# A change to a kernel

A Trainium2 kernel in Tile. Each change is traced through the code before it is run; then its result is given, and at the end why.

## The kernel

This version passes the check below.

~~~python
import heapq
from contextlib import ExitStack
import concourse.bass as bass
import concourse.tile as tile
from concourse import bass_isa, mybir
from concourse._compat import with_exitstack
from concourse.masks import make_identity
F32 = mybir.dt.float32
BF16 = mybir.dt.bfloat16
U32 = mybir.dt.uint32
AF = mybir.ActivationFunctionType
ALU = mybir.AluOpType
AX = mybir.AxisListType
P = 128
C = 256
NK = C // P
TOK = 4096
NT = TOK // P
CH = 4
NCHUNK = NT // CH
CW = CH * P
G = 32
GC = C // G
ROW = 64
CODES = 1024
CK = 32
HEADS = 4
DH = 32
URGENT = 3000
LAGR = 0.03
LAG2 = 0.2
LAG3 = 0.68
@with_exitstack
def kernel_body(
    ctx: ExitStack,
    tc: tile.TileContext,
    x, xT, emb, emb_rows, wf, bf, wg, bg, wh, bh,
    w1, b1, w2, b2, w3, b3,
    w_qkv, w_out, b_out, gamma, beta,
    out,
):
    nc = tc.nc
    nb = x.shape[0]
    ctx.enter_context(nc.allow_non_contiguous_dma(reason="small weight vectors"))
    const = ctx.enter_context(tc.tile_pool(name="const", bufs=1))
    xa = ctx.enter_context(tc.tile_pool(name="xa", bufs=8))
    xb = ctx.enter_context(tc.tile_pool(name="xb", bufs=5))
    s1p = ctx.enter_context(tc.tile_pool(name="s1p", bufs=2))
    s2p = ctx.enter_context(tc.tile_pool(name="s2p", bufs=1))
    s3p = ctx.enter_context(tc.tile_pool(name="s3p", bufs=2))
    wts = ctx.enter_context(tc.tile_pool(name="wts", bufs=1))
    small = ctx.enter_context(tc.tile_pool(name="small", bufs=2))
    dram = ctx.enter_context(tc.tile_pool(name="dram", bufs=2, space=bass.MemoryType.DRAM))
    ps_m = ctx.enter_context(tc.tile_pool(name="ps_m", bufs=4, space=bass.MemoryType.PSUM))
    ps_w = ctx.enter_context(tc.tile_pool(name="ps_w", bufs=2, space=bass.MemoryType.PSUM))
    def bank(name):
        return ps_m.tile([P, 512], F32, tag="pm", name=name)
    def wide(name):
        return ps_w.tile([P, 1024], F32, tag="pw", name=name)
    ident = const.tile([P, P], F32, name="ident")
    make_identity(nc, ident)
    def blocks(name, size, value):
        t = const.tile([P, P], F32, name=name)
        nc.gpsimd.memset(t, value)
        v = t.rearrange("p (g c) -> p g c", c=size)
        n = P // size
        nc.gpsimd.affine_select(
            out=v, in_=v, compare_op=ALU.is_ge, fill=0.0, base=0,
            pattern=[[-size, n], [0, size]], channel_multiplier=1,
        )
        nc.gpsimd.affine_select(
            out=v, in_=v, compare_op=ALU.is_ge, fill=0.0, base=size - 1,
            pattern=[[size, n], [0, size]], channel_multiplier=-1,
        )
        return t
    gmat = blocks("gmat", GC, 1.0 / GC)
    ngmat = const.tile([P, P], F32, name="ngmat")
    nc.vector.tensor_scalar(ngmat, gmat, -1.0, None, ALU.mult)
    dmat = const.tile([P, P], F32, name="dmat")
    nc.vector.tensor_tensor(dmat, ident, gmat, ALU.subtract)
    hmask = blocks("hmask", DH, 1.0)
    neg_mat = s1p.tile([P, P], F32, tag="t4", name="neg_mat", bufs=5)
    nc.vector.memset(neg_mat, -1.0)
    neg32 = const.tile([P, 32], F32, name="neg32")
    nc.vector.memset(neg32, -1.0)
    half = const.tile([P, 1], F32, name="half")
    nc.vector.memset(half, 0.5)
    mhalf = const.tile([P, 4], F32, name="mhalf")
    nc.vector.memset(mhalf, -0.5)
    eps5 = const.tile([P, 1], F32, name="eps5")
    nc.vector.memset(eps5, 1e-5)
    PARTS = 3
    ones3 = const.tile([P, P], BF16, name="ones3")
    nc.gpsimd.memset(ones3, 0.0)
    nc.gpsimd.memset(ones3[0:PARTS, :], 1.0)
    below = const.tile([P, PARTS - 1], F32, name="below")
    nc.gpsimd.memset(below, 1.0)
    nc.gpsimd.affine_select(
        out=below, in_=below, compare_op=ALU.is_ge, fill=0.0, base=-1,
        pattern=[[-1, PARTS - 1]], channel_multiplier=1,
    )
    def row_tile(name):
        t = const.tile([P, 2, C], BF16, name=name)
        nc.gpsimd.memset(t, 0.0)
        return t
    h_row, qv_row, x_row = row_tile("h_row"), row_tile("qv_row"), row_tile("x_row")
    def put_row(dst, v, weight, tag, plus=None):
        v3 = small.tile([P, NK, PARTS], F32, tag="v3", name=f"v3_{tag}")
        nc.scalar.copy(v3, v.unsqueeze(2).to_broadcast([P, NK, PARTS]))
        pb = bank(f"prow_{tag}")
        weight(pb[:PARTS, :C], v3, plus)
        row = small.tile([PARTS, C], F32, tag="prow", name=f"row_{tag}", bufs=1)
        nc.scalar.copy(row, pb[:PARTS, :C])
        for n in range(PARTS - 1):
            top = small.tile([PARTS, C], BF16, tag="ptop", name=f"top_{tag}_{n}", bufs=1)
            nc.gpsimd.tensor_copy(top, row)
            off = small.tile([PARTS, C], F32, tag="poff", name=f"off_{tag}_{n}", bufs=1)
            nc.gpsimd.tensor_tensor(off, top, below[0:PARTS, n : n + 1].to_broadcast([PARTS, C]), ALU.mult)
            nc.gpsimd.tensor_tensor(row, row, off, ALU.subtract)
        nc.gpsimd.tensor_copy(dst[0:PARTS, :, :], row.unsqueeze(1).to_broadcast([PARTS, 2, C]))
    def by_weight(w):
        def make(out, v3, plus):
            for k in range(NK):
                nc.tensor.matmul(
                    out, lhsT=v3[:, k, :], rhs=w[:, k, :], start=(k == 0), stop=(plus is None and k == NK - 1),
                    skip_group_check=True,
                )
            for k in range(NK if plus is not None else 0):
                nc.tensor.matmul(
                    out[:, k * P : (k + 1) * P], lhsT=plus[:, k, :], rhs=ident, start=False, stop=(k == NK - 1),
                    skip_group_check=True,
                )
        return make
    def by_identity(out, v3, plus):
        for k in range(NK):
            nc.tensor.matmul(out[:, k * P : (k + 1) * P], lhsT=v3[:, k, :], rhs=ident, start=True, stop=True)
    e_raw = s2p.tile([P, NK, CODES], F32, tag="x0b", name="e_raw", bufs=2)
    nc.sync.dma_start(out=e_raw, in_=emb.rearrange("(k p) n -> p k n", p=P))
    e2 = const.tile([P, NK, CODES], F32, name="e2")
    nc.scalar.mul(e2, e_raw, 2.0)
    e_sq = s2p.tile([P, NK, CODES], F32, tag="x2b", name="e_sq", bufs=2)
    nc.vector.tensor_tensor(e_sq, e_raw, e_raw, ALU.mult)
    ne2 = const.tile([P, CODES], F32, name="ne2")
    for hf in range(2):
        pe = bank(f"pe_{hf}")
        for k in range(NK):
            nc.tensor.matmul(
                pe, lhsT=neg_mat, rhs=e_sq[:, k, hf * 512 : (hf + 1) * 512],
                start=(k == 0), stop=(k == NK - 1),
            )
        nc.scalar.copy(ne2[:, hf * 512 : (hf + 1) * 512], pe)
    def load_wfg(t):
        nc.sync.dma_start(out=t[:, :, 0:CK], in_=wf.rearrange("(k p) n -> p k n", p=P))
        nc.sync.dma_start(out=t[:, :, CK : 2 * CK], in_=wg.rearrange("(k p) n -> p k n", p=P))
    w_src = w_qkv.rearrange("(k p) (s n) -> p k s n", p=P, s=3)
    gam = s3p.tile([P, C], F32, tag="v2", name="gam", bufs=5)
    nc.scalar.dma_start(out=gam, in_=gamma.rearrange("(o n) -> o n", o=1).to_broadcast([P, C]))
    def centred(src, name):
        t = const.tile([P, 2, C], F32, name=name)
        nc.scalar.dma_start(out=t[:, 0, :], in_=src)
        m = small.tile([P, 1], F32, tag="cen", name=f"cen_{name}")
        nc.vector.tensor_reduce(m, t[:, 0, :], AX.X, ALU.add)
        nc.vector.tensor_scalar(m, m, -1.0 / C, None, ALU.mult)
        nc.vector.tensor_scalar(t[:, 0, :], t[:, 0, :], m, None, ALU.add)
        nc.vector.tensor_tensor(t[:, 1, :], t[:, 0, :], gam, ALU.mult)
        return t
    wo2 = centred(w_out, "wo2")
    bo2 = centred(b_out.rearrange("(o n) -> o n", o=1).to_broadcast([P, C]), "bo2")
    nc.vector.tensor_scalar(bo2, bo2, float(DH ** 0.5 / HEADS), None, ALU.mult)
    bfg = const.tile([P, 1], F32, name="bfg")
    for n, v in enumerate((bf, bf, bg, bg)):
        nc.scalar.dma_start(out=bfg[n * CK : (n + 1) * CK, :], in_=v.rearrange("(n o) -> n o", o=1))
    bh3 = const.tile([P, NK, PARTS], F32, name="bh3")
    for n in range(PARTS):
        nc.scalar.dma_start(out=bh3[:, :, n], in_=bh.rearrange("(k p) -> p k", p=P))
    one = const.tile([P, 1], F32, name="one")
    nc.vector.memset(one, 1.0)
    bet = const.tile([P, NK], F32, name="bet")
    nc.scalar.dma_start(out=bet, in_=beta.rearrange("(k p) -> p k", p=P))
    wrow_raw = const.tile([P, NK, 4], F32, name="wrow_raw")
    for n, w in enumerate((w1, w2, w3)):
        nc.scalar.dma_start(out=wrow_raw[:, :, n : n + 1], in_=w.rearrange("(k p o) -> p k o", p=P, o=1))
    wrow_n = const.tile([P, NK, P], F32, name="wrow_n")
    nc.vector.memset(wrow_n, 0.0)
    brow = const.tile([P, 1], F32, name="brow")
    nc.vector.memset(brow, 0.0)
    for n, bias in enumerate((b1, b2, b3)):
        for j in range(4):
            col = 32 * j + n
            nc.scalar.dma_start(out=brow[col : col + 1, :], in_=bias.rearrange("(n o) -> n o", o=1))
    attn = []
    for n in range(2):
        t = const.tile([P, CH, P], F32, name=f"attn_{n}")
        nc.vector.memset(t, 0.0)
        attn.append(t)
    m8s = []
    for n in range(4):
        t = const.tile([P, 8], F32, name=f"m8_{n}")
        nc.vector.memset(t, 3.0e38)
        m8s.append(t)
    def stats_tile(name):
        return small.tile([P, NK, NCHUNK, 6], F32, tag="gn_st", name=name, bufs=3)
    def chunk_stats(st, xt, ch):
        for k in range(NK):
            nc.vector.bn_stats(st[:, k, ch, :], xt[:, k, :])
    def gn_finish(st, kind, b):
        tag = f"{kind}_{b}"
        mv = small.tile([P, NK, 2], F32, tag="gn_mv", name=f"mv_{tag}")
        for k in range(NK):
            nc.vector.bn_aggr(mv[:, k, :], st[:, k, :, :].rearrange("p c s -> p (c s)"))
        mean = mv[:, :, 0]
        pg = bank(f"pg_{tag}")
        nc.tensor.matmul(pg[:, 0:NK], lhsT=dmat, rhs=mean, start=True, stop=True)
        nc.tensor.matmul(pg[:, NK : 2 * NK], lhsT=ngmat, rhs=mean, start=True, stop=True)
        d2 = small.tile([P, NK], F32, tag="gn_d", name=f"d_{tag}")
        nc.scalar.activation(d2, pg[:, 0:NK], AF.Square)
        pv = bank(f"pv_{tag}")
        nc.tensor.matmul(pv[:, 0:NK], lhsT=gmat, rhs=mv[:, :, 1], start=True, stop=False)
        nc.tensor.matmul(pv[:, 0:NK], lhsT=gmat, rhs=d2, start=False, stop=True)
        scale = small.tile([P, NK], F32, tag=f"gn_s{kind}", name=f"s_{tag}", bufs=3)
        nc.scalar.activation(scale, pv[:, 0:NK], AF.Identity, bias=eps5)
        nmean = small.tile([P, NK], F32, tag=f"gn_nm{kind}", name=f"nm_{tag}", bufs=3)
        nc.scalar.copy(nmean, pg[:, NK : 2 * NK])
        nc.gpsimd.tensor_tensor(scale, scale, mhalf[:, 0:NK], ALU.pow)
        nbias = small.tile([P, NK], F32, tag=f"gn_nb{kind}", name=f"nb_{tag}", bufs=3)
        nc.gpsimd.tensor_tensor(nbias, nmean, scale, ALU.mult)
        return scale, nmean, nbias
    def scaled(t, scale, engine):
        for k in range(NK):
            v = t[:, k]
            if engine is nc.scalar:
                nc.scalar.activation(v, v, AF.Copy, scale=scale[:, k : k + 1])
            else:
                engine.tensor_scalar(v, v, scale[:, k : k + 1], None, ALU.mult)
    norm0 = {}
    def stats0(b):
        tag = f"s0_{b}"
        st = stats_tile(f"st_{tag}")
        src = xT[b].rearrange("(k p) n -> p k n", p=P)
        for ch in range(NCHUNK):
            xt = xb.tile([P, NK, CW], F32, tag="xb", name=f"xs_{tag}_{ch}")
            nc.sync.dma_start(out=xt, in_=src[:, :, ch * CW : (ch + 1) * CW])
            chunk_stats(st, xt, ch)
            yield 1.5
        with tc.high_priority(offset=URGENT):
            norm0[b] = gn_finish(st, "n0", b)
        yield 2
    x2_d, norm2 = {}, {}
    def stage1(b):
        tag = f"s1_{b}"
        scale, _, nbias = norm0.pop(b)
        src = xT[b].rearrange("(k p) n -> p k n", p=P)
        tok = x[b].rearrange("(t p) c -> p t c", p=P)
        xt, xc, xn, nx2, pxt = {}, {}, {}, {}, {}
        def load(ch):
            xt[ch] = xa.tile([P, NK, CW], F32, tag="xa", name=f"xt_{tag}_{ch}")
            nc.sync.dma_start(out=xt[ch], in_=src[:, :, ch * CW : (ch + 1) * CW])
        def tokens(ch):
            xc[ch] = s1p.tile([P, CH, C], F32, tag="xc", name=f"xc_{tag}_{ch}")
            nc.sync.dma_start(out=xc[ch], in_=tok[:, ch * CH : (ch + 1) * CH, :])
        def norm(ch):
            xn[ch] = s1p.tile([P, NK, CW], F32, tag="xn", name=f"xn_{tag}_{ch}")
            sq = s1p.tile([P, NK, CW], F32, tag="t4", name=f"sq_{tag}_{ch}", bufs=5)
            for k in range(NK):
                nc.scalar.activation(
                    xn[ch][:, k, :], xt[ch][:, k, :], AF.Identity, bias=nbias[:, k : k + 1], scale=scale[:, k : k + 1]
                )
                nc.scalar.activation(
                    sq[:, k, :], xt[ch][:, k, :], AF.Square, bias=nbias[:, k : k + 1], scale=scale[:, k : k + 1]
                )
            px = bank(f"px_{tag}_{ch}")
            for t in range(CH):
                for k in range(NK):
                    nc.tensor.matmul(
                        px[32 * t : 32 * t + 32, :P], lhsT=neg32, rhs=sq[:, k, t * P : (t + 1) * P],
                        start=(k == 0), stop=(k == NK - 1),
                    )
            xrow = small.tile([P, P], F32, tag="xrow", name=f"xrow_{tag}_{ch}", bufs=1)
            nc.scalar.copy(xrow, px[:, :P])
            pxt[ch] = bank(f"pxt_{tag}_{ch}")
            nc.tensor.transpose(pxt[ch][:, :P], xrow, ident)
        def norm_rows(ch):
            px = pxt.pop(ch)
            nx2[ch] = small.tile([P, CH], F32, tag="x2", name=f"nx2_{tag}_{ch}")
            nc.vector.tensor_copy(nx2[ch], px[:, :P].rearrange("p (t n) -> p t n", n=32)[:, :, 0])
        st1 = stats_tile(f"st1_{tag}")
        def back(ch):
            for k in range(NK):
                pt = bank(f"pt_{tag}_{ch}_{k}")
                for t in range(CH):
                    nc.tensor.transpose(
                        pt[:, t * P : (t + 1) * P], xc[ch][:, t, k * P : (k + 1) * P], ident
                    )
                nc.scalar.copy(xt[ch][:, k, :], pt)
            chunk_stats(st1, xt[ch], ch)
        load(0)
        load(1)
        norm(0)
        norm_rows(0)
        tokens(0)
        wfg_n = wts.tile([P, NK, 2 * CK], F32, tag="wfg_n", name=f"wfg_{tag}")
        load_wfg(wfg_n)
        wh_n = wts.tile([P, NK, C], F32, tag="wh_n", name=f"wh_{tag}")
        nc.sync.dma_start(out=wh_n, in_=wh.rearrange("(k p) n -> p k n", p=P))
        yield 4
        for ch in range(NCHUNK):
            for t in range(CH):
                T = ch * CH + t
                nn = s1p.tile([P, CODES], F32, tag="t4", name=f"nn_{tag}_{T}", bufs=5)
                nc.scalar.activation(nn, ne2, AF.Identity, bias=nx2[ch][:, t : t + 1])
                pd = wide(f"pd_{tag}_{T}")
                for hf in range(2):
                    cols = slice(hf * 512, (hf + 1) * 512)
                    for k in range(NK):
                        nc.tensor.matmul(
                            pd[:, cols], lhsT=xn[ch][:, k, t * P : (t + 1) * P], rhs=e2[:, k, cols],
                            start=(k == 0), stop=(k == NK - 1),
                        )
                nd = s1p.tile([P, CODES], F32, tag="t4", name=f"nd_{tag}_{T}", bufs=5)
                m8 = m8s[T % 4]
                nc.vector.tensor_tensor_reduce(
                    out=nd, in0=pd, in1=nn, scale=1.0, scalar=-3.0e38, op0=ALU.add, op1=ALU.max,
                    accum_out=m8[:, 0:1],
                )
                i8 = small.tile([P, 8], U32, tag="i8", name=f"i8_{tag}_{T}", bufs=4)
                nc.vector.max_index(i8, m8, nd)
                nc.gpsimd.indirect_dma_start(
                    out=xc[ch][:, t, :], out_offset=None,
                    in_=emb_rows, in_offset=bass.IndirectOffsetOnAxis(ap=i8[:, 0:1], axis=0),
                    compute_op=ALU.add,
                )
                yield 4
                if t == 1:
                    if ch + 2 < NCHUNK:
                        load(ch + 2)
                    if ch + 1 < NCHUNK:
                        norm(ch + 1)
                        yield 2
                if t == 2:
                    if ch + 1 < NCHUNK:
                        norm_rows(ch + 1)
                    if ch > 0:
                        back(ch - 1)
                        yield 2
                    if ch + 1 < NCHUNK:
                        tokens(ch + 1)
        back(NCHUNK - 1)
        yield 3
        with tc.high_priority(offset=URGENT):
            scale, nmean, _ = gn_finish(st1, "n1", b)
            scaled(wfg_n, scale, nc.scalar)
            scaled(wh_n, scale, nc.vector)
            pb = bank(f"pb_{tag}")
            for n in range(4):
                for k in range(NK):
                    nc.tensor.matmul(
                        pb[n * CK : (n + 1) * CK, 0:1], lhsT=wfg_n[:, k, (n // 2) * CK : (n // 2 + 1) * CK],
                        rhs=nmean[:, k : k + 1], start=(k == 0), stop=(k == NK - 1),
                    )
            bfg_n = small.tile([P, 1], F32, tag="bfg_n", name=f"bfg_{tag}")
            nc.scalar.activation(bfg_n, pb[:, 0:1], AF.Identity, bias=bfg)
            put_row(h_row, nmean, by_weight(wh_n), f"h_{tag}", plus=bh3)
        yield 5
        hs = {}
        st2 = stats_tile(f"st2_{tag}")
        def attend(ch):
            X = xt[ch]
            pfg = bank(f"pfg_{tag}_{ch}")
            HW = CW // 2
            for k in range(NK):
                for n in range(4):
                    nc.tensor.matmul(
                        pfg[n * CK : (n + 1) * CK, :HW], lhsT=wfg_n[:, k, (n // 2) * CK : (n // 2 + 1) * CK],
                        rhs=X[:, k, (n % 2) * HW : (n % 2 + 1) * HW], start=(k == 0), stop=(k == NK - 1),
                    )
            fg = s1p.tile([2 * CK, 2, HW], F32, tag="t4", name=f"fg_{tag}_{ch}", bufs=5)
            for n in range(2):
                part = slice(2 * n * CK, 2 * (n + 1) * CK)
                nc.scalar.activation(fg[:, n, :], pfg[part, :HW], AF.Identity, bias=bfg_n[part, :])
            ph = wide(f"ph_{tag}_{ch}").rearrange("p (t c) -> p t c", c=C)
            for t in range(CH):
                for k in range(NK):
                    nc.tensor.matmul(
                        ph[:, t, :], lhsT=X[:, k, t * P : (t + 1) * P], rhs=wh_n[:, k, :],
                        start=(t % 2 == 0 and k == 0), stop=False, skip_group_check=True,
                    )
                if t % 2 == 1:
                    nc.tensor.matmul(
                        ph[:, t - 1 : t + 1, :], lhsT=ones3, rhs=h_row, start=False, stop=True, skip_group_check=True
                    )
            hs[ch] = s1p.tile([P, CH, C], F32, tag="xn", name=f"h_{tag}_{ch}")
            nc.scalar.copy(hs[ch], ph)
            at = attn[ch % 2]
            for n in range(2):
                psc = bank(f"psc_{tag}_{ch}_{n}").rearrange("p (t i) -> p t i", i=P)
                part = slice(n * CK, (n + 1) * CK)
                for t in range(2):
                    cols = slice(t * P, (t + 1) * P)
                    nc.tensor.matmul(psc[:, t, :], lhsT=fg[part, 1, cols], rhs=fg[part, 0, cols], start=True, stop=True)
                for r in range(2):
                    rows = slice(r * ROW, (r + 1) * ROW)
                    nc.scalar.activation(at[rows, 2 * n : 2 * n + 2, rows], psc[rows, 0:2, rows], AF.Tanh, scale=0.5)
            for r in range(2):
                rows = slice(r * ROW, (r + 1) * ROW)
                nc.scalar.activation(at[rows, :, rows], at[rows, :, rows], AF.Identity, scale=0.5, bias=half[rows, :])
        x2_d[b] = []
        def mix(ch):
            at = attn[ch % 2]
            po = wide(f"po_{tag}_{ch}").rearrange("p (k n) -> p k n", k=NK)
            for t in range(CH):
                for k in range(NK):
                    nc.tensor.matmul(
                        po[:, k, t * P : (t + 1) * P], lhsT=hs[ch][:, t, k * P : (k + 1) * P], rhs=at[:, t, :],
                        start=True, stop=True,
                    )
            nc.vector.tensor_tensor(xt[ch], po, xt[ch], ALU.add)
            chunk_stats(st2, xt[ch], ch)
            d = dram.tile([P, NK, CW], F32, tag=f"x2_{ch}", name=f"x2_{tag}_{ch}", bufs=4)
            nc.sync.dma_start(out=d, in_=xt[ch])
            x2_d[b].append(d)
        attend(0)
        yield 6
        for ch in range(NCHUNK):
            if ch + 1 < NCHUNK:
                attend(ch + 1)
                yield 6
            mix(ch)
            yield 4
        with tc.high_priority(offset=URGENT):
            norm2[b] = gn_finish(st2, "n2", b)
        yield 2
    gates_d, rows_d = {}, {}
    def rows2(b):
        tag = f"r2_{b}"
        scale, nmean, _ = norm2[b]
        with tc.high_priority(offset=URGENT):
            pb = bank(f"pbr_{tag}")
            for k in range(NK):
                nc.scalar.activation(
                    wrow_n[:, k, :].rearrange("p (j n) -> p j n", n=32)[:, :, 0:3],
                    wrow_raw[:, k : k + 1, 0:3].to_broadcast([P, 4, 3]), AF.Copy, scale=scale[:, k : k + 1],
                )
            for k in range(NK):
                nc.tensor.matmul(
                    pb[:, 0:1], lhsT=wrow_n[:, k, :], rhs=nmean[:, k : k + 1], start=(k == 0), stop=(k == NK - 1)
                )
            brow_n = small.tile([P, 1], F32, tag="brow_n", name=f"brow_{tag}")
            nc.scalar.activation(brow_n, pb[:, 0:1], AF.Identity, bias=brow)
        x01 = small.tile([P, NT, 2], F32, tag="x01", name=f"x01_{tag}", bufs=3)
        rd = dram.tile([3, 2, 4, CW], F32, tag="rows", name=f"rows_{tag}", bufs=3)
        for h in range(2):
            pr = bank(f"pr_{tag}_{h}")
            for j in range(4):
                xt = xb.tile([P, NK, CW], F32, tag="xb", name=f"xr_{tag}_{h}_{j}")
                nc.sync.dma_start(out=xt, in_=x2_d[b][4 * h + j])
                part = slice(32 * j, 32 * j + 32)
                for k in range(NK):
                    nc.tensor.matmul(
                        pr[part, :], lhsT=wrow_n[:, k, part], rhs=xt[:, k, :], start=(k == 0), stop=(k == NK - 1)
                    )
            rows = s1p.tile([P, CW], F32, tag="t4", name=f"rows_{tag}_{h}", bufs=5)
            nc.scalar.activation(rows, pr, AF.Identity, bias=brow_n)
            for n in range(3):
                for j in range(4):
                    nc.sync.dma_start(out=rd[n : n + 1, h, j, :], in_=rows[32 * j + n : 32 * j + n + 1, :])
            pt = bank(f"prt_{tag}_{h}")
            for t in range(CH):
                nc.tensor.transpose(pt[:, t * P : (t + 1) * P], rows[:, t * P : (t + 1) * P], ident)
            nc.vector.tensor_copy(
                x01[:, 16 * h : 16 * h + 16, :].rearrange("p (j t) n -> p j t n", t=CH),
                pt.rearrange("p (t j n) -> p j t n", j=4, n=32)[:, :, :, 0:2],
            )
            yield 4
        rows_d[b] = x01, rd
    def stage2(b):
        tag = f"s2_{b}"
        HT = TOK // 2
        x01, rd = rows_d.pop(b)
        ext = small.tile([P, 2], F32, tag="ext", name=f"ext_{tag}", bufs=1)
        nc.vector.tensor_reduce(ext[:, 0:1], x01[:, :, 0], AX.X, ALU.max)
        nc.vector.tensor_reduce(ext[:, 1:2], x01[:, :, 0], AX.X, ALU.min, negate=True)
        ab = small.tile([P, 2], F32, tag="ab", name=f"ab_{tag}", bufs=1)
        nc.gpsimd.partition_all_reduce(ab, ext, P, bass_isa.ReduceOp.max)
        nmax = small.tile([P, NT], F32, tag="nmax", name=f"nmax_{tag}", bufs=1)
        nc.vector.tensor_scalar(nmax, x01[:, :, 1], ab[:, 0:1], -1.0, ALU.mult, ALU.mult)
        nc.vector.scalar_tensor_tensor(nmax, x01[:, :, 1], ab[:, 1:2], nmax, op0=ALU.mult, op1=ALU.min)
        den = small.tile([P, 2, NT], F32, tag="den", name=f"den_{tag}", bufs=1)
        num = small.tile([P, 2, NT], F32, tag="num", name=f"num_{tag}", bufs=1)
        halves = []
        for h in range(2):
            x0b = s2p.tile([P, HT], F32, tag="x0b", name=f"x0b_{tag}_{h}", bufs=2)
            x2b = s2p.tile([P, HT], F32, tag="x2b", name=f"x2b_{tag}_{h}", bufs=2)
            for dst, n in ((x0b, 0), (x2b, 2)):
                nc.sync.dma_start(
                    out=dst, in_=rd[n : n + 1, h, :, :].rearrange("o j n -> o (j n)").to_broadcast([P, HT])
                )
            halves.append((x0b, x2b))
        yield 2
        for h, (x0b, x2b) in enumerate(halves):
            for T in range(NT):
                ex = s2p.tile([P, HT], F32, tag="ex", name=f"ex_{tag}_{h}_{T}", bufs=2)
                nc.scalar.activation(
                    ex, x0b, AF.Exp, bias=nmax[:, T : T + 1], scale=x01[:, T, 1:2], accum_out=den[:, h, T : T + 1]
                )
                nc.vector.tensor_tensor_reduce(
                    out=ex, in0=ex, in1=x2b, scale=1.0, scalar=0.0, op0=ALU.mult, op1=ALU.add,
                    accum_out=num[:, h, T : T + 1],
                )
                yield 2.4
        gate = small.tile([P, NT], F32, tag="gate", name=f"gate_{tag}", bufs=1)
        nc.vector.tensor_tensor(gate, den[:, 0, :], den[:, 1, :], ALU.add)
        nc.vector.reciprocal(gate, gate)
        nsum = small.tile([P, NT], F32, tag="nsum", name=f"nsum_{tag}", bufs=1)
        nc.vector.tensor_tensor(nsum, num[:, 0, :], num[:, 1, :], ALU.add)
        nc.vector.tensor_tensor(gate, gate, nsum, ALU.mult)
        nc.scalar.activation(gate, gate, AF.Exp, scale=-1.0)
        nc.vector.tensor_scalar(gate, gate, 1.0, None, ALU.add)
        nc.vector.reciprocal(gate, gate)
        pg = bank(f"pgt_{tag}")
        nc.tensor.transpose(pg[:NT, :P], gate, ident)
        grow = small.tile([NT, P], F32, tag="grow", name=f"grow_{tag}")
        nc.vector.tensor_copy(grow, pg[:NT, :P])
        gd = dram.tile([NT, P], F32, tag="gate", name=f"gd_{tag}")
        nc.sync.dma_start(out=gd, in_=grow)
        gates_d[b] = gd
        yield 4
    def stage3(b):
        tag = f"s3_{b}"
        dst = out[b].rearrange("(t p) c -> p t c", p=P)
        scale, nmean, _ = norm2.pop(b)
        gd, x2 = gates_d.pop(b), x2_d.pop(b)
        st3 = stats_tile(f"st3_{tag}")
        x3 = []
        wk_n = wts.tile([P, NK, P], F32, tag="wk_n", name=f"wk_{tag}")
        nc.sync.dma_start(out=wk_n, in_=w_src[:, :, 1, :])
        wqv_n = wts.tile([P, NK, 2 * P], F32, tag="wqv_n", name=f"wqv_{tag}")
        nc.sync.dma_start(out=wqv_n[:, :, 0:P], in_=w_src[:, :, 0, :])
        nc.sync.dma_start(out=wqv_n[:, :, P:], in_=w_src[:, :, 2, :])
        xm = small.tile([P, NK], F32, tag="xm", name=f"xm_{tag}")
        nc.gpsimd.tensor_tensor(xm, bet, nmean, ALU.subtract)
        put_row(x_row, xm, by_identity, f"x_{tag}")
        for ch in range(NCHUNK):
            xt = xb.tile([P, NK, CW], F32, tag="xb", name=f"xg_{tag}_{ch}")
            nc.sync.dma_start(out=xt, in_=x2[ch])
            gb = s3p.tile([P, CW], F32, tag="gb", name=f"gb_{tag}_{ch}")
            nc.sync.dma_start(
                out=gb,
                in_=gd[ch * CH : (ch + 1) * CH, :].rearrange("t p -> (t p)").rearrange("(o n) -> o n", o=1)
                .to_broadcast([P, CW]),
            )
            u = s3p.tile([P, NK, CW], F32, tag="u4", name=f"u_{tag}_{ch}")
            for k in range(NK):
                nc.scalar.activation(u[:, k, :], gb, AF.Identity, bias=one, scale=scale[:, k : k + 1])
                nc.vector.scalar_tensor_tensor(
                    xt[:, k, :], xt[:, k, :], nmean[:, k : k + 1], u[:, k, :], op0=ALU.add, op1=ALU.mult
                )
            chunk_stats(st3, xt, ch)
            d = dram.tile([P, NK, CW], F32, tag=f"x3_{ch}", name=f"x3_{tag}_{ch}")
            nc.sync.dma_start(out=d, in_=xt)
            x3.append(d)
            yield 4
        with tc.high_priority(offset=URGENT):
            scale, nmean, _ = gn_finish(st3, "n3", b)
            scaled(wk_n, scale, nc.scalar)
            scaled(wqv_n, scale, nc.vector)
            put_row(qv_row, nmean, by_weight(wqv_n), f"qv_{tag}")
        yield 4
        nkm = small.tile([P, NCHUNK], F32, tag="nkm", name=f"nkm_{tag}")
        ks = small.tile([P, NCHUNK], F32, tag="ks", name=f"ks_{tag}")
        al = small.tile([P, NCHUNK], F32, tag="al", name=f"al_{tag}")
        ksum = small.tile([P, 1], F32, tag="ksum", name=f"ksum_{tag}")
        ctxa = wts.tile([P, P], F32, tag="ctxa", name=f"ctx_{tag}")
        qvs, qTs = {}, []
        def queries(ch):
            qv = qvs.pop(ch)
            pq = bank(f"pq_{tag}_{ch}")
            for t in range(CH):
                nc.tensor.transpose(pq[:, t * P : (t + 1) * P], qv[:, t, 0, :], ident)
            qT = s3p.tile([P, CW], F32, tag="v2", name=f"qT_{tag}_{ch}", bufs=5)
            nc.scalar.activation(qT, pq, AF.Copy, scale=float(DH ** -0.5))
            qd_ = dram.tile([P, CW], F32, tag=f"qT_{ch}", name=f"qd_{tag}_{ch}")
            nc.sync.dma_start(out=qd_, in_=qT)
            qTs.append(qd_)
        for ch in range(NCHUNK):
            xt = xb.tile([P, NK, CW], F32, tag="xb", name=f"xk_{tag}_{ch}")
            nc.sync.dma_start(out=xt, in_=x3[ch])
            pk = bank(f"pk_{tag}_{ch}")
            for k in range(NK):
                nc.tensor.matmul(pk, lhsT=wk_n[:, k, :], rhs=xt[:, k, :], start=(k == 0), stop=(k == NK - 1))
            now = nkm[:, ch : ch + 1]
            nc.vector.tensor_reduce(now, pk, AX.X, ALU.max, negate=True)
            if ch > 0:
                last = nkm[:, ch - 1 : ch]
                nc.gpsimd.tensor_scalar(now, now, last, None, ALU.min)
                nc.scalar.activation(al[:, ch : ch + 1], last, AF.Exp, scale=-1.0, bias=now)
            kx = s3p.tile([P, CW], F32, tag="v2", name=f"kx_{tag}_{ch}", bufs=5)
            nc.scalar.activation(kx, pk, AF.Exp, bias=now, accum_out=ks[:, ch : ch + 1])
            if ch > 0:
                nc.gpsimd.tensor_tensor(ksum, ksum, al[:, ch : ch + 1], ALU.mult)
                nc.gpsimd.tensor_tensor(ksum, ksum, ks[:, ch : ch + 1], ALU.add)
            else:
                nc.gpsimd.tensor_copy(ksum, ks[:, 0:1])
            qv = s3p.tile([P, CH, 2, P], F32, tag="u4", name=f"qv_{tag}_{ch}")
            qvs[ch] = qv
            for pr in range(CH // 2):
                pqv = bank(f"pqv_{tag}_{ch}_{pr}").rearrange("p (j n) -> p j n", j=2)
                for j in range(2):
                    t = 2 * pr + j
                    for k in range(NK):
                        nc.tensor.matmul(
                            pqv[:, j, :], lhsT=xt[:, k, t * P : (t + 1) * P], rhs=wqv_n[:, k, :],
                            start=(j == 0 and k == 0), stop=False, skip_group_check=True,
                        )
                nc.tensor.matmul(pqv, lhsT=ones3, rhs=qv_row, start=False, stop=True, skip_group_check=True)
                nc.scalar.copy(qv[:, 2 * pr : 2 * pr + 2, :, :].rearrange("p j s n -> p j (s n)"), pqv)
            pkt = bank(f"pkt_{tag}_{ch}")
            for t in range(CH):
                nc.tensor.transpose(pkt[:, t * P : (t + 1) * P], kx[:, t * P : (t + 1) * P], ident)
            ek = s3p.tile([P, CH, P], F32, tag="v2", name=f"ek_{tag}_{ch}", bufs=5)
            nc.scalar.copy(ek.rearrange("p t d -> p (t d)"), pkt)
            yield 5
            if ch > 0:
                queries(ch - 1)
            q4 = qv[:, :, 0, :].rearrange("p t (h d) -> p t h d", d=DH)
            qm = small.tile([P, CH, HEADS], F32, tag="qm", name=f"qm_{tag}_{ch}")
            nc.vector.tensor_reduce(qm, q4, AX.X, ALU.max)
            nc.gpsimd.tensor_tensor(q4, q4, qm.unsqueeze(3).to_broadcast([P, CH, HEADS, DH]), ALU.subtract)
            nc.scalar.activation(qv[:, :, 0, :], qv[:, :, 0, :], AF.Exp)
            qd = small.tile([P, CH, HEADS], F32, tag="qd", name=f"qd_{tag}_{ch}")
            nc.vector.tensor_reduce(qd, q4, AX.X, ALU.add)
            nc.vector.reciprocal(qd, qd)
            nc.gpsimd.tensor_tensor(q4, q4, qd.unsqueeze(3).to_broadcast([P, CH, HEADS, DH]), ALU.mult)
            pc = bank(f"pc_{tag}_{ch}")
            for t in range(CH):
                nc.tensor.matmul(pc[:, :P], lhsT=ek[:, t, :], rhs=qv[:, t, 1, :], start=(t == 0), stop=(t == CH - 1))
            if ch > 0:
                nc.vector.scalar_tensor_tensor(
                    ctxa, ctxa, al[:, ch : ch + 1], pc[:, :P], op0=ALU.mult, op1=ALU.add
                )
            else:
                nc.vector.tensor_copy(ctxa, pc[:, :P])
            yield 5
        queries(NCHUNK - 1)
        rk = small.tile([P, 1], F32, tag="rk", name=f"rk_{tag}")
        nc.vector.reciprocal(rk, ksum)
        with tc.high_priority(offset=URGENT):
            pt = bank(f"pct_{tag}")
            nc.tensor.transpose(pt[:, :P], ctxa, ident)
            ctx_bd = wts.tile([P, P], F32, tag="ctx_bd", name=f"ctxbd_{tag}")
            nc.vector.tensor_tensor(ctx_bd, pt[:, :P], hmask, ALU.mult)
            pw = bank(f"pw_{tag}")
            nc.tensor.matmul(pw, lhsT=ctx_bd, rhs=wo2, start=True, stop=True)
            wctx = wts.tile([P, 2, C], F32, tag="wctx", name=f"wctx_{tag}")
            nc.vector.scalar_tensor_tensor(
                wctx, pw.rearrange("p (s c) -> p s c", s=2), rk, bo2, op0=ALU.mult, op1=ALU.add
            )
        yield 4
        for ch in range(NCHUNK):
            xt = xb.tile([P, NK, CW], F32, tag="xb", name=f"xo_{tag}_{ch}")
            nc.sync.dma_start(out=xt, in_=x3[ch])
            qT = s3p.tile([P, CW], F32, tag="qo", name=f"qo_{tag}_{ch}")
            nc.sync.dma_start(out=qT, in_=qTs[ch])
            y = s3p.tile([P, CH, C], F32, tag="u4", name=f"y_{tag}_{ch}")
            for pr in range(2):
                ss = small.tile([P, 2], F32, tag="ln_ss", name=f"lss_{tag}_{ch}_{pr}")
                pos = []
                for j in range(2):
                    t = 2 * pr + j
                    po = bank(f"po_{tag}_{ch}_{t}").rearrange("p (s c) -> p s c", s=2)
                    nc.tensor.matmul(po, lhsT=qT[:, t * P : (t + 1) * P], rhs=wctx, start=True, stop=True)
                    nc.scalar.activation(po[:, 0, :], po[:, 0, :], AF.Square, accum_out=ss[:, j : j + 1])
                    pos.append(po)
                rs = small.tile([P, 2], F32, tag="ln_rs", name=f"lrs_{tag}_{ch}_{pr}")
                nc.gpsimd.tensor_scalar(rs, ss, 1.0 / C, 1e-3, ALU.mult, ALU.add)
                nc.gpsimd.tensor_tensor(rs, rs, mhalf[:, 0:2], ALU.pow)
                px = bank(f"pxo_{tag}_{ch}_{pr}").rearrange("p (j c) -> p j c", c=C)
                for j in range(2):
                    t = 2 * pr + j
                    for k in range(NK):
                        nc.tensor.matmul(
                            px[:, j, k * P : (k + 1) * P], lhsT=xt[:, k, t * P : (t + 1) * P], rhs=ident,
                            is_transpose=True, start=(j == 0 and k == 0), stop=False, skip_group_check=True,
                        )
                nc.tensor.matmul(px, lhsT=ones3, rhs=x_row, start=False, stop=True, skip_group_check=True)
                xs = s3p.tile([P, 2, C], F32, tag="v2", name=f"xs_{tag}_{ch}_{pr}", bufs=5)
                nc.scalar.copy(xs, px)
                for j in range(2):
                    t = 2 * pr + j
                    nc.vector.scalar_tensor_tensor(
                        y[:, t, :], pos[j][:, 1, :], rs[:, j : j + 1], xs[:, j, :], op0=ALU.mult, op1=ALU.add
                    )
                yield 3
            nc.sync.dma_start(out=dst[:, ch * CH : (ch + 1) * CH, :], in_=y)
    tasks = []
    for b in range(nb):
        if b > 0:
            tasks.append((b - 0.6, 0.3, stats0(b), 14))
        tasks.append((b, 1.0, stage1(b), 263))
        tasks.append((b + 1 + LAGR, 0.1, rows2(b), 8))
        tasks.append((b + 1 + LAG2, 1.0, stage2(b), 160))
        tasks.append((b + 2 + LAG3, 1.0, stage3(b), 170))
    for _ in stats0(0):
        pass
    queue = [(start, n) for n, (start, _, _, _) in enumerate(tasks)]
    heapq.heapify(queue)
    while queue:
        now, n = heapq.heappop(queue)
        _, length, gen, total = tasks[n]
        step = next(gen, None)
        if step is not None:
            heapq.heappush(queue, (now + length * step / total, n))
def kernel(
    x, L0_conv_embeddings, L1_conv_Wf, L1_conv_bf, L1_conv_Wg, L1_conv_bg, L1_conv_Wh, L1_conv_bh,
    L2_conv_w1, L2_conv_b1, L2_conv_w2, L2_conv_b2, L2_conv_w3, L2_conv_b3,
    L3_conv_w_qkv, L3_conv_w_out, L3_conv_b_out, L3_conv_gamma, L3_conv_beta,
):
    import numpy as np
    import concourse.bacc as bacc
    from concourse.bass_utils import run_bass_kernel_spmd
    x = np.asarray(x)
    emb = np.asarray(L0_conv_embeddings)
    given = [
        ("x", x.reshape(x.shape[0], TOK, C)),
        ("xT", x.reshape(x.shape[0], TOK, C).transpose(0, 2, 1)),
        ("emb", emb),
        ("emb_rows", emb.T),
        ("wf", L1_conv_Wf), ("bf", L1_conv_bf), ("wg", L1_conv_Wg), ("bg", L1_conv_bg),
        ("wh", L1_conv_Wh), ("bh", L1_conv_bh),
        ("w1", L2_conv_w1), ("b1", L2_conv_b1), ("w2", L2_conv_w2), ("b2", L2_conv_b2),
        ("w3", L2_conv_w3), ("b3", L2_conv_b3),
        ("w_qkv", L3_conv_w_qkv), ("w_out", L3_conv_w_out), ("b_out", L3_conv_b_out),
        ("gamma", L3_conv_gamma), ("beta", L3_conv_beta),
    ]
    nc = bacc.Bacc("TRN2", target_bir_lowering=False, num_devices=1)
    arrays, args = {}, []
    for name, a in given:
        a = np.ascontiguousarray(a)
        arrays[f"in_{name}"] = a
        args.append(nc.dram_tensor(f"in_{name}", a.shape, mybir.dt.from_np(a.dtype), kind="ExternalInput").ap())
    o = nc.dram_tensor("out_0", (x.shape[0], TOK, C), F32, kind="ExternalOutput").ap()
    with tile.TileContext(nc) as tc:
        kernel_body(tc, *args, o)
    r = run_bass_kernel_spmd(nc, [arrays], core_ids=[0])
    return r.results[0]["out_0"].reshape(x.shape)
~~~

## The check

Each version is built for the chip and then run in the instruction-level simulator with its race detector on. The run must end, and the outputs must be finite and agree with the reference within bounds. A version can fail by a data race, a semaphore race, a deadlock, NaN or inf, wrong values, a read of memory that it has not written, or a refusal by the build. The simulator fills memory that was never written with NaN and refuses most reads of bytes that still belong to an earlier tile. Tile gives a tile its slot at its first write; tiles of one tag take their slots in the order in which the code first writes them, while other ready work may be reordered; a deadlock over slots is found when the kernel is built.

## Change 1, to the kernel above

~~~diff
--- before.py
+++ after.py
@@ -698,7 +698,7 @@
         tasks.append((b, 1.0, stage1(b), 263))
         tasks.append((b + 1 + LAGR, 0.1, rows2(b), 8))
         tasks.append((b + 1 + LAG2, 1.0, stage2(b), 160))
-        tasks.append((b + 2 + LAG3, 1.0, stage3(b), 170))
+        tasks.append((b + 2 + (LAG3 if b + 1 < nb else LAG2), 1.0, stage3(b), 170))
     for _ in stats0(0):
         pass
     queue = [(start, n) for n, (start, _, _, _) in enumerate(tasks)]
~~~

### Trace

1. The single hunk moves the heap start of `stage3(b)` for the last sample, b = nb-1, from nb+1.68 to nb+1.2. No instruction, shape or index changes. Only the trace order changes: Python dictionary pops, first-write order within tags, and slot pressure on tags such as `pm`, `pw`, `xb`, `t4` and the `small` ones. The value of nb is not printed. Times below use L = nb-1.

2. Real lengths come from the yield sums.
- `stage2`: 2 + 64×2.4 + 4 = 159.6 against 160. It starts at b+1.2. The gate segment runs after 155.6 units, at b+1.2+0.9725 = b+2.1725, and sets `gates_d[b] = gd`.
- `stage3`: first loop 8×4 = 32, then 4, then 8×10 = 80, then 4, then 16×3 = 48, total 168. The constant 170 only scales the pace, so the 2-unit gap is harmless.
- `rows2`: 8 units over 0.1, from b+1.03 to b+1.13.

3. Does `gates_d.pop(b)` find its key? `stage3(L)` first runs at L+2.2 and the gate segment ran at L+2.1725. `stage2(L)` is popped once more at L+1.2+159.6/160 = L+2.1975 and is exhausted. `norm2[L]` and `x2_d[L]` were set in `stage1(L)`, near L+1, and `rows2(L)` read them by L+1.13. All three pops succeed, by a margin of 0.0275.

4. Does the earlier start overlap `stage3(L-1)`? That task starts at L-1+2.68 = L+1.68 and lasts 168/170 = 0.988, ending at L+2.668. `stage3(L)` now starts at L+2.2, so for nb ≥ 2 the two interleave for 0.47. Previously the start was L+2.68, after the end at L+2.668. At L+2.2 the older task has done 0.52×170 = 88.4 units. The older task leads by 88.4 units throughout, since both share one pace.

5. Timeline of the older task A = L-1 in its own units: second loop chunk ch starts at 36+10ch, with its second half at 41+10ch. So ch5 runs at 86 and 91, ch6 at 96 and 101, ch7 at 106 and 111. `queries(7)` and `wctx` come at 116. Output pairs run from 120 in steps of 3. The newer task B = L, in A's units: first segment at 88.4, gating chunks at 88.4+4ch, `gn_finish` and `put_row(qv_row...)` at 120.4, second loop from 124.4.

6. `x_row` is one constant tile, `row_tile("x_row")`, created once. B's first segment calls `put_row(x_row, xm, by_identity, ...)` at 88.4, traced before A's readers `nc.tensor.matmul(px, lhsT=ones3, rhs=x_row, ...)` at 120 onward. Dependencies follow trace order, so A's output would add B's `bet - nmean`. If the run got that far, sample L-1 would carry a wrong row offset: finite and ordered, not a race. `qv_row` is rewritten at 120.4, after A's last reader at 106, so that one is sound.

7. Can B's first segment get slots? `wts` has `bufs=1`. B allocates `wk_n` and `wqv_n` at 88.4 and writes them with `nc.sync.dma_start`. A's tiles of those tags still have readers at 96 and 106: `matmul(pk, lhsT=wk_n...)` and `rhs=wqv_n`. B's loads must wait for those. This alone is no cycle, provided A's ch6 and ch7 can finish without anything stuck behind B. Ready work may be reordered, so the sync queue need not block.

8. Tags shared by A's ch6, ch7 and B's gating loop follow.
- `u4` has 2 slots. Write order: A qv5 (86), B u0 (88.4), B u1 (92.4), A qv6 (96), B u2 (96.4), B u3 (100.4), B u4 (104.4), A qv7 (106). qv5 is released by `queries(5)` at 101. So from 96, qv5 and qv6 hold both slots. B u2 needs qv5 released, which needs `queries(5)`: a `pm` bank and a `v2` slot, neither depending on u2. It can be reordered ahead, so this resolves.
- `xb` has 5 slots. B's xg2 holds one until u2 exists, while A's xk7 follows B's xg0 to xg4 in order. xg0 and xg1 are released by their DRAM stores.

9. Those stores write `dram.tile(tag=f"x3_{ch}")` in a pool with `bufs=2`. A keeps one tile of each tag until its output loop and B writes another; they fit. u2 to u4 cycle through the slot that `queries(5)` frees and qv7 then obtains one. No cycle forms here.

10. Later overlap, from 124.4. B's `ctxa` follows A's last read at 116. `qT_{ch}` in DRAM fits. `u4`: A y0 (120 to 123), B qv0 (124.4), A y1 (126 to 129), y2 (first written 132), B qv1 (134.4), y3 (138). B's qv0 is released by `queries(0)` at 139.4, whose `qT` (tag `v2`) and `pq` (tag `pm`) come in tag order after A's `xs` and `po` tiles at 138. At 138 `xs` takes a `v2` slot, with kx1 freed and ek1 held, 5 slots being enough. The `pm` tiles at 138 are po, po, px: px is released by the `xs` copy, while both po wait for y3's slot. That leaves 2 of 4 banks for `pq` at 139.4. `queries(0)` completes, qv0 frees, y3 proceeds. The same pattern repeats with at most 2 banks pinned until `queries` runs, so no slot cycle appears, though the margin is thin.

11. Ranking. The stale-sample `x_row` of step 6 is certain on every schedule when nb ≥ 2. A slot deadlock from steps 7 to 10 is possible but each traced cycle opened. With nb = 1 nothing overlaps. The size of the error depends on how group means differ between samples. The forecast is wrong values in sample nb-2.

Verdict before the run: it gives wrong values (chance of passing: 10 in 100).

### Result

The version deadlocked.

~~~text
DeadlockException: Deadlock detected!
Tile qv_s3_15_1_40954 (needed by I-40961, InstTensorCopy from kernel.py::615) is waiting for a slot of tag 'u4' of pool 's3p' (bufs=2); all of that tag's slots are held by qv_s3_15_0_40834, y_s3_14_2_40921.
Tile xk_s3_15_3_41214 (needed by I-41215, InstDMACopy from kernel.py::586) is waiting for a slot of tag 'xb' of pool 'xb' (bufs=5); all of that tag's slots are held by xk_s3_15_2_41091, xo_s3_14_2_40917, xo_s3_14_3_40997, xo_s3_14_4_41066, xo_s3_14_5_41169.
Tile pxo_s3_14_2_1_40986 (needed by I-40987, InstMatmult from kernel.py::680) is waiting for a slot of tag 'pm' of pool 'ps_m' (bufs=4); all of that tag's slots are held by po_s3_14_2_2_40977, po_s3_14_2_3_40980, pqv_s3_15_1_0_40955, pqv_s3_15_1_1_40962.
Tile qo_s3_14_5_41171 (needed by I-41172, InstDMACopy from kernel.py::662) is waiting for a slot of tag 'qo' of pool 's3p' (bufs=2); all of that tag's slots are held by qo_s3_14_3_40999, qo_s3_14_4_41068.
If the tiles on a line above must be live at the same time, raise bufs= for their tag or give some of them another tag.
  line 741, in kernel: with tile.TileContext(nc) as tc:
~~~

## Trying a fix

The message closes a cycle over `u4` (2 slots) and `pm` (4). The earlier start puts `qv_s3_15_1` (134.4 in the trace's units) between the halves of `y_s3_14_2` (132 and 135). `qv_s3_15_0` stays live until `queries(0)` at 139.4, so both `u4` slots are held. Behind it `pqv_s3_15_1_0` and `_1` keep two banks, and two `po_s3_14_2` tiles keep the others until y's second half, which needs `pxo_s3_14_2_1`. The `xb` and `qo` lines only queue behind this. Step 10 missed that interleaving. The repair needs two more slots for sample 15: tag `xn`, also 4096 bytes, is idle once the last `stage1` ends, so no space is added. The overlap also lets sample 15 rewrite `x_row` before sample 14 reads it (step 6), so that write moves behind `queries(NCHUNK - 1)`.

~~~diff
--- before.py
+++ after.py
@@ -539,5 +539,5 @@
         xm = small.tile([P, NK], F32, tag="xm", name=f"xm_{tag}")
         nc.gpsimd.tensor_tensor(xm, bet, nmean, ALU.subtract)
-        put_row(x_row, xm, by_identity, f"x_{tag}")
+        up, utag = (s3p, "u4") if b + 1 < nb else (s1p, "xn")
         for ch in range(NCHUNK):
             xt = xb.tile([P, NK, CW], F32, tag="xb", name=f"xg_{tag}_{ch}")
@@ -549,5 +549,5 @@
                 .to_broadcast([P, CW]),
             )
-            u = s3p.tile([P, NK, CW], F32, tag="u4", name=f"u_{tag}_{ch}")
+            u = up.tile([P, NK, CW], F32, tag=utag, name=f"u_{tag}_{ch}")
             for k in range(NK):
                 nc.scalar.activation(u[:, k, :], gb, AF.Identity, bias=one, scale=scale[:, k : k + 1])
@@ -601,5 +601,5 @@
             else:
                 nc.gpsimd.tensor_copy(ksum, ks[:, 0:1])
-            qv = s3p.tile([P, CH, 2, P], F32, tag="u4", name=f"qv_{tag}_{ch}")
+            qv = up.tile([P, CH, 2, P], F32, tag=utag, name=f"qv_{tag}_{ch}")
             qvs[ch] = qv
             for pr in range(CH // 2):
@@ -642,4 +642,5 @@
             yield 5
         queries(NCHUNK - 1)
+        put_row(x_row, xm, by_identity, f"x_{tag}")
         rk = small.tile([P, 1], F32, tag="rk", name=f"rk_{tag}")
         nc.vector.reciprocal(rk, ksum)
@@ -661,5 +662,5 @@
             qT = s3p.tile([P, CW], F32, tag="qo", name=f"qo_{tag}_{ch}")
             nc.sync.dma_start(out=qT, in_=qTs[ch])
-            y = s3p.tile([P, CH, C], F32, tag="u4", name=f"y_{tag}_{ch}")
+            y = up.tile([P, CH, C], F32, tag=utag, name=f"y_{tag}_{ch}")
             for pr in range(2):
                 ss = small.tile([P, 2], F32, tag="ln_ss", name=f"lss_{tag}_{ch}_{pr}")
~~~

Sample 14 keeps `u4` alone and sample 15 needs two `xn` slots. Then `pm` tiles live only within one segment, at most three at once. `x_row` is rewritten at 204.4, after the last read at 165; two live `xm` tiles fit `bufs=2`. The load of `wk_n` still waits for sample 14, but its first reader comes at 120.4, after the release. SBUF use is unchanged. An overlooked shared tag is the remaining risk. Chance of passing: 88 in 100.

The patched version passed the check.

The run confirms that the patched build orders all its instructions and that the outputs agree. It was not run on a chip. The patch cures the fault: sample 15 still starts at 17.2, on idle `xn` slots. It gives up the early `x_row` write of every sample. No run tested that move alone, so the step 6 overwrite stays a reading of the code. The loads of `wk_n` and `wqv_n` still wait on single slots.

## Why change 1 failed

The rule comes from the check's description and the message: a tile keeps its slot until its last use, and the tiles of one tag are first written in code order. In straight code like this kernel's, if, for every tag, fewer than `bufs` earlier tiles of that tag are live in trace order at each first write, no cycle over slots can form. Before the change sample 14 ended at 17.668 and sample 15 started at 17.68, so no two `stage3` tasks met in `u4`. The same gap protected `x_row`: a constant tile that two samples share must be rewritten only after the older sample's last read in trace order, since Tile orders accesses by the trace.

On a chip. The build stops while the instructions are being ordered, so no program exists and nothing reaches a chip.

The trace in hindsight. Step 10 went wrong. It listed "y2 (first written 132), B qv1 (134.4), y3 (138)" and then tested only time 138, as if qv1 had its slot and y3 were the first tile to wait. Tile y2 is stored only after its second pair, traced at 135.

The step also left out the two `pqv` banks of chunk 1. Two `pqv`, two `po` and one `px` make five banks against `bufs=4`, so "at most 2 banks pinned" is false, as is step 11's "each traced cycle opened".

The `x_row` overwrite of step 6 follows from the code, but the build stopped before it could show, and the patched version removes it together with the cycle. The times in steps 2, 4 and 5 recount correctly. Step 1 names `pw` and `t4` among the tags under changed pressure, but `stage3` uses neither, and their last tiles are traced before sample 15 starts it.

To carry over. When a start time makes two instances of one stage interleave, walk every segment in trace order and count the live tiles of each shared tag. Count as held every PSUM bank with a reader that still waits for a slot, directly or through another tile.
